# A change to a kernel

A Trainium2 kernel in raw Bass. Each change is traced through the code before it is run; then its result is given, and at the end why.

## The inputs

From the reference program:

~~~python
kernel_name = 'mk_sandwich_d1_jaxref_r8_cf1b76'
~~~

The reference program's inputs, by name, type and shape:

~~~text
L0_attn_x: float32 [16, 256, 256]
L0_attn_W_Q: float32 [16, 256, 128]
L0_attn_W_K: float32 [16, 256, 128]
L0_attn_W_V: float32 [16, 256, 128]
L0_attn_W_O: float32 [16, 128, 256]
L0_attn_b_Q: float32 [16, 128]
L0_attn_b_K: float32 [16, 128]
L0_attn_b_V: float32 [16, 128]
L0_attn_b_O: float32 [256]
L0_ffn_gate_W_packed: int32 [2048, 128]
L0_ffn_gate_scales: float32 [2048, 8]
L0_ffn_up_W_packed: int32 [2048, 128]
L0_ffn_up_scales: float32 [2048, 8]
L0_ffn_down_W_packed: int32 [256, 1024]
L0_ffn_down_scales: float32 [256, 64]
~~~

## The kernel

This version passes the check below. Parts that the changes do not touch are left out, as marked.

~~~python
import concourse.bass as bass
from concourse import mybir
from contextlib import ExitStack
F32 = mybir.dt.float32
F32R = mybir.dt.float32r
I32 = mybir.dt.int32
F16 = mybir.dt.float16
ALU = mybir.AluOpType
ACT = mybir.ActivationFunctionType
P = 128
D = 256
KT = D // P
HEADS = 16
E = 128
SEQ = 256
CHUNK = 512
TT = CHUNK // P
TOKENS = 16 * SEQ
NCH = TOKENS // CHUNK
HG = 4
EPS = 1e-5
MASKED = -100000.0 * float(E) ** 0.5
SCALE = float(E) ** -0.5
# ... lines 24 to 29 stand in the diff
    def __init__(self, sem, value=0):
        self.sem, self.value = sem, value
    def add(self, ins, by=1):
# ... lines 33 to 39 stand in the diff
        def sem(name):
            return ctx.enter_context(nc.semaphore(name))
        wq_p = [sb(f"wq_{s}", [P, HEADS, KT, E], F32R) for s in ("hi", "lo")]
# ... lines 43 to 49 stand in the diff
        bias_v = sb("bias_v", [P, HEADS])
        bias_o = sb("bias_o", [P, D])
        mask = sb("mask", [P, SEQ])
        ident = sb("ident", [P, P])
        power = sb("power", [P, TT])
        x_in = sb("x_in", [P, TT, D])
        x_res = sb("x_res", [P, TT, D])
        xn = sb("xn", [P, TT, D])
        xnT = [sb(f"xnT_{s}", [P, KT, CHUNK], F32R) for s in ("hi", "lo")]
# ... lines 59 to 67 stand in the diff
        stats = sb("stats", [P, TT, 6])
        mv = sb("mv", [P, TT, 2])
        var_eps = sb("var_eps", [P, TT])
        rstd = sb("rstd", [P, TT])
        token = sb("token", [P, 2])
        FB, UB = 3, 3
        fbank = [ctx.enter_context(nc.psum_tensor(f"fbank{i}", [P, 512], F32)) for i in range(FB)]
        ubank = [ctx.enter_context(nc.psum_tensor(f"ubank{i}", [P, 512], F32)) for i in range(UB)]
        obank = [ctx.enter_context(nc.psum_tensor(f"obank{i}", [P, 2, D], F32)) for i in range(2)]
# ... lines 77 to 82 stand in the diff
        s_res_used = sem("residual_added")
        s_stored = sem("x1_stored")
# ... lines 85 to 87 left out
        s_xn = sem("xn_ready")
# ... lines 89 to 98 left out
        s_out = sem("out_ready")
        s_out_used = sem("out_evacuated")
# ... lines 101 to 116 stand in the diff
        FULL0 = KT + 2
        def step_plan(j):
            plan = [("q", j + 1), ("k", j + 1)]
            if j == HEADS - 2:
                plan += [("xT", kt) for kt in range(KT)]
            plan += [("pT", j)]
            if j % HG == 0:
# ... lines 124 to 126 left out
            if j < HEADS - 1:
# ... lines 128 to 130 left out
        order = [(j, what) for j in range(HEADS) for what in step_plan(j)]
        place = {}
        for j, what in order:
            if what[0] in FULLS:
                group = j // HG if what[0] == "v" else 0
                place[what + (group,)] = len(place)
        assert len(place) == FPC
        def full_index(kind, n, group=0):
            return place[(kind, n, group)]
        block = ctx.enter_context(nc.Block())
# ... lines 141 to 175 stand in the diff
                if bias is None:
                    return act.activation(dst, bank, ACT.Copy)
                return act.activation(dst, bank, ACT.Identity, bias=bias)
            def full(n, dst, bank, bias=None):
                act.wait_ge(s_full, n + 1)
# ... lines 181 to 187 stand in the diff
                               scale=-1.0, accum_out=sums[i][b][:, 1:2]).then_inc(s_exp, 1)
            for kt in range(KT):
                full(kt, xnT[0][:, kt, :], fbank[kt % FB][:])
            act.wait_ge(s_bias, 64)
            full(KT, qT[0][0][:], fbank[KT % FB][:], bias_q[:, 0:1])
# ... lines 193 to 201 stand in the diff
                        n = c * FPC + (FULL0 + i)
                        h = m % HEADS
                        if kind == "q":
                            full(n, qT[h % 2][0][:], bank, bias_q[:, h:h + 1])
                        elif kind == "k":
                            full(n, kT[h % 2][0][:], bank, bias_k[:, h:h + 1])
                        elif kind == "v":
                            full(n, v[0][:, m, :], bank)
                        elif kind == "z":
# ... lines 211 to 213 left out
                    elif kind == "pT":
                        for b in range(2):
# ... lines 216 to 224 stand in the diff
                nc.tensor.matmul(out, a[0], b[0], start=start, stop=False, skip_group_check=skip)
                nc.tensor.matmul(out, a[0], b[1], start=False, stop=False, skip_group_check=skip)
                return nc.tensor.matmul(out, a[1], b[0], start=False, stop=stop,
                                        skip_group_check=skip)
            def bank_free(n):
                pe.wait_ge(s_lo, n - FB + 1)
            def project(n, bank, w, h, first):
                bank_free(n)
                for kt in range(KT):
                    last = three(bank, [p[:, h, kt, :] for p in w], [p[:, kt, :] for p in xnT],
                                 kt == 0, kt == KT - 1)
                last.then_inc(s_full, 1)
            def transpose_x(n, kt, bank):
                for t in range(TT):
                    last = nc.tensor.transpose(bank[:, t * P:(t + 1) * P],
                                               xn[:, t, kt * P:(kt + 1) * P], ident[:])
                last.then_inc(s_full, 1)
            def scores(i, b, bank):
                q, k = qT[i], kT[i]
                o = b * SEQ
                three(bank[:, 0:P], [p[:, o:o + P] for p in q], [p[:, o:o + P] for p in k],
                      True, True)
                three(bank[:, P:384], [p[:, o + P:o + SEQ] for p in q],
                      [p[:, o:o + SEQ] for p in k], True, True).then_inc(s_scores, 1)
            pe.wait_ge(s_const, 3)
            pe.wait_ge(s_xn, 1)
# ... lines 251 to 257 stand in the diff
                    bank_free(n)
                for kt in range(KT):
                    last = three(fbank[n % FB][:], [p[:, 0, kt, :] for p in w],
                                 [p[:, kt, :] for p in xnT], kt == 0, kt == KT - 1)
# ... lines 262 to 265 left out
            with pe.Fori(0, NCH) as c:
                base = c * FPC
                for j, what in order:
                    kind, m = what
                    if kind in FULLS:
                        i = full_index(kind, m, j // HG if kind == "v" else 0)
                        bank = fbank[(FULL0 + i) % FB]
                        n = base + (FULL0 + i)
# ... lines 274 to 280 stand in the diff
                    elif kind == "xT":
                        bank_free(n)
                        if m == 0:
                            pe.wait_ge(s_xn, c + 2)
# ... lines 285 to 291 stand in the diff
                                         [p[:, kt, m * P:(m + 1) * P] for p in xnT],
                                         [p[:, j:j + HG, kt, :] for p in wv_p],
                                         kt == 0, kt == KT - 1)
                        last.then_inc(s_full, 1)
                    elif kind == "scores":
                        pe.wait_ge(s_lo, base + (FULL0 + full_index("k", m) + 1))
                        for b in range(2):
                            u = 2 * m + b
                            if m == HEADS:
                                pe.wait_ge(s_pT_lo, c * UPC + (UPC - 1 + b))
                            elif u >= UB:
                                pe.wait_ge(s_pT_lo, c * UPC + (u - UB + 1))
                            scores(h % 2, b, ubank[(u % UPC) % UB])
                    elif kind == "pT":
# ... lines 306 to 312 stand in the diff
                            nc.tensor.transpose(bank[:, 2 * P:384], pr[:, 2 * P:384],
                                                ident[:]).then_inc(s_pT, 1)
                    elif kind == "z":
                        bank_free(n)
                        if m % HG == 0:
                            pe.wait_ge(s_lo, base + (FULL0 + full_index("v", TT - 1, m // HG) + 1))
                        e0 = (m % HG) * E
                        for b in range(2):
                            pe.wait_ge(s_pT_lo, c * UPC + (2 * m + b + 1))
                            o = b * SEQ
                            three(bank[:, o:o + SEQ], [p[:, 2 * b, e0:e0 + E] for p in v],
                                  [p[:, 0:SEQ] for p in pT[b]], True, False)
                            last = three(bank[:, o + P:o + SEQ],
                                         [p[:, 2 * b + 1, e0:e0 + E] for p in v],
                                         [p[:, SEQ:384] for p in pT[b]], False, True)
                        last.then_inc(s_full, 1)
                    elif kind == "out":
# ... lines 330 to 336 stand in the diff
                                         [p[:, m, :] for p in wo_p],
                                         m == 0 and t % 2 == 0, m == HEADS - 1, skip=True)
                        if m == HEADS - 1:
                            last.then_inc(s_out, 1)
        @block.vector
        def _(dve):
            chain = Tally(s_dve)
            def after(ins, loop=None):
                chain.add(ins)
                dve.wait_ge(s_dve, chain.value if loop is None else loop + chain.value)
            def full(n, dst, hi, bank, bias=None):
                dve.wait_ge(s_hi, n + 1)
                if bias is None:
                    ins = dve.tensor_tensor(dst, bank, hi.bitcast(F32), ALU.subtract)
                else:
                    ins = dve.scalar_tensor_tensor(dst, bank, bias, hi.bitcast(F32),
                                                   ALU.add, ALU.subtract)
                ins.then_inc(s_lo, 1)
            def mask_scores(u, i, b, bank):
                dve.wait_ge(s_scores, u + 1)
# ... lines 357 to 363 stand in the diff
            def normalise(u, i, b, loop):
# ... lines 365 to 371 stand in the diff
                for i in (t, t + 1):
                    last = dve.bn_stats(stats[:, i, :], src[:, i, :])
                after(last, loop)
# ... lines 375 to 379 left out
            def standardise(dst, src, t):
# ... lines 381 to 384 left out
            def finish_x1(part, c, loop):
# ... lines 386 to 392 left out
                elif part == 4:
                    dve.wait_ge(s_xres, c * 16 + 16)
                    dve.tensor_tensor(xn[:], xn[:], x_res[:], ALU.add).then_inc(s_res_used, 1)
            def norm_next_x(part, c, loop):
                if part in (0, 1):
                    dve.wait_ge(s_x, c * 16 + 32)
                    stats_of(x_in, 2 * part, loop)
                    if part == 1:
                        moments()
                elif part in (2, 3):
                    dve.wait_ge(s_rstd, c * 2 + 3)
                    dve.wait_ge(s_stored, c * 16 + 16)
# ... lines 405 to 410 stand in the diff
                stats_of(x_in, t, None)
            moments()
            dve.wait_ge(s_rstd, 1)
            for t in (0, 2):
                last = standardise(xn, x_in, t)
            last.then_inc(s_xn, 1)
            for kt in range(KT):
                full(kt, xnT[1][:, kt, :], xnT[0][:, kt, :], fbank[kt % FB][:])
            dve.wait_ge(s_bias, 64)
            full(KT, qT[0][1][:], qT[0][0][:], fbank[KT % FB][:], bias_q[:, 0:1])
            full(KT + 1, kT[0][1][:], kT[0][0][:], fbank[(KT + 1) % FB][:], bias_k[:, 0:1])
            dve.wait_ge(s_const, 3)
            for b in range(2):
# ... lines 424 to 430 stand in the diff
                loop = c * per_step
                for j, what in order:
                    kind, m = what
                    h = m % HEADS
                    if kind in FULLS:
                        i = full_index(kind, m, j // HG if kind == "v" else 0)
# ... lines 437 to 440 left out
                        elif kind == "k":
                            full(n, kT[h % 2][1][:], kT[h % 2][0][:], bank, bias_k[:, h:h + 1])
                        elif kind == "v":
                            full(n, v[1][:, m, :], v[0][:, m, :], bank)
                        elif kind == "z":
                            full(n, zT[1][:], zT[0][:], bank, bias_v[:, h:h + 1])
                            if j < 5:
# ... lines 448 to 453 stand in the diff
                        for b in range(2):
                            u = 2 * m + b
                            dve.wait_ge(s_pT_hi, c * UPC + (u + 1))
                            dve.tensor_tensor(pT[b][1][:], ubank[u % UB][:, 0:384],
                                              pT[b][0][:].bitcast(F32),
                                              ALU.subtract).then_inc(s_pT_lo, 1)
                    elif kind == "scores":
# ... lines 461 to 476 left out
        def _(pool):
# ... lines 478 to 483 left out
            pool.affine_select(out=mask[:, P:SEQ], in_=mask[:, P:SEQ], compare_op=ALU.is_ge,
# ... lines 485 to 488 left out
            def roots(count, loop):
                pool.wait_ge(s_var, count)
                pool.sem_inc(s_pool_held, 1)
                chain.add(pool.tensor_scalar(var_eps[:], mv[:, :, 1], EPS, 1.0, ALU.add, ALU.mult))
# ... lines 493 to 533 stand in the diff
        x_res = sb("x1_res", [P, TT, D])
        xn = sb("x1n", [P, TT, D])
        y = sb("y", [P, TT, D])
        xnT = [sb(f"x1nT_{s}", [P, KT, CHUNK], F32R) for s in ("hi", "lo")]
        sq = [sb(f"sq{i}", [P, CHUNK]) for i in range(2)]
        th = [sb(f"th{i}", [P, CHUNK]) for i in range(2)]
        act_v = [sb(f"inter{i}", [P, CHUNK]) for i in range(2)]
        iT = [[sb(f"iT{i}_{s}", [P, CHUNK], F32R) for s in ("hi", "lo")] for i in range(4)]
# ... lines 542 to 545 left out
        token = sb("token2", [P, 2])
# ... lines 547 to 561 stand in the diff
        s_rstd = sem("rstd2_ready")
        s_xn = sem("x1n_ready")
# ... lines 564 to 573 left out
        s_down = sem("down_ready")
# ... lines 575 to 591 stand in the diff
            if j == NT - 2:
                return [("xT", 0), ("down", j), ("gu", j + 2)]
            return [("gu", j + 2), ("down", j)]
        order = [(j, what) for j in range(NT) for what in plan(j)]
        block = ctx.enter_context(nc.Block())
# ... lines 597 to 610 stand in the diff
                if c is NCH - 1:
                    sp.dma_start(x_in[:], x1_v[:, 0:TT, :]).then_inc(s_x, 16)
                else:
                    sp.dma_start(x_in[:], x1_v[:, bass.ds((c + 1) * TT, TT), :]).then_inc(s_x, 16)
            def finish(c):
                sp.wait_ge(s_y, c + 1)
                sp.dma_start(out_v[:, bass.ds((c - 1) * TT, TT), :], y[:]).then_inc(s_stored, 16)
            def residual(c):
                sp.dma_start(x_res[:], x1_v[:, bass.ds(c * TT, TT), :]).then_inc(s_xres, 16)
            look_ahead(0)
            sp.wait_ge(s_y, 1)
# ... lines 622 to 630 left out
            sp.wait_ge(s_stored, 16 + NCH * 16)
        @block.scalar
        def _(act):
            def x_hi(kt, count):
                act.wait_ge(s_xT, count)
                act.activation(xnT[0][:, kt, :], (gbank, hbank)[kt][2][:],
                               ACT.Copy).then_inc(s_xT_hi, 1)
            def square(n, j):
                act.wait_ge(s_gu, n + 1)
                act.activation(sq[j % 2][:], gbank[slot(j)][:], ACT.Square).then_inc(s_sq, 1)
            def tanh(n, j):
                act.wait_ge(s_arg, n + 1)
                act.activation(th[j % 2][:], th[j % 2][:], ACT.Tanh,
                               scale=GELU_C * GELU_A).then_inc(s_tanh, 1)
# ... lines 645 to 655 stand in the diff
            tanh(0, 0)
# ... lines 657 to 659 left out
            with act.Fori(0, NCH) as c:
                base = c * NT
                for j, (kind, m) in order:
                    if kind == "xT":
                        for kt in range(KT):
                            x_hi(kt, c * KT + (KT + kt + 1))
# ... lines 666 to 669 left out
                act.wait_ge(s_stored, c * 16 + 16)
# ... lines 671 to 675 left out
        def _(pe):
            def three(out, a, b, start, stop, skip=False):
                nc.tensor.matmul(out, a[0], b[0], start=start, stop=False, skip_group_check=skip)
                nc.tensor.matmul(out, a[0], b[1], start=False, stop=False, skip_group_check=skip)
                return nc.tensor.matmul(out, a[1], b[0], start=False, stop=stop,
                                        skip_group_check=skip)
            def transpose_x(count):
                pe.wait_ge(s_xn, count)
                for kt in range(KT):
                    bank = (gbank, hbank)[kt][2]
                    for t in range(TT):
                        last = nc.tensor.transpose(bank[:, t * P:(t + 1) * P],
                                                   xn[:, t, kt:D:KT], ident[:])
# ... lines 689 to 703 stand in the diff
                base = c * NT
                for j, (kind, m) in order:
                    if kind == "xT":
                        pe.wait_ge(s_inter, base + (m + NT - 1))
                        transpose_x(c + 2)
                    elif kind == "gu":
                        if m == NT:
                            pe.wait_ge(s_xT_lo, c * KT + 2 * KT)
                            pe.wait_ge(s_inter, base + NT)
                        elif 3 <= m < NT:
                            pe.wait_ge(s_inter, base + (m - 2))
                        gate_up(m)
                    else:
                        pe.wait_ge(s_iT_hi, base + (m + 1))
                        pe.wait_ge(s_iT_lo, base + (m + 1))
# ... lines 719 to 727 stand in the diff
        @block.vector
        def _(dve):
            chain = Tally(s_dve)
            def after(ins, loop=None):
                chain.add(ins)
                dve.wait_ge(s_dve, chain.value if loop is None else loop + chain.value)
            def stats_of(src, t, loop):
                for i in (t, t + 1):
                    last = dve.bn_stats(stats[:, i, :], src[:, i, :])
                after(last, loop)
# ... lines 738 to 747 left out
            def finish_y(part, c, loop):
# ... lines 749 to 756 left out
                else:
                    t = 2 * (part - 4)
                    dve.wait_ge(s_xres, c * 16 + 16)
# ... lines 760 to 763 left out
            def norm_next_x(part, c, loop):
                if part in (0, 1):
                    dve.wait_ge(s_x, c * 16 + 32)
# ... lines 767 to 769 left out
                elif part in (2, 3):
                    dve.wait_ge(s_rstd, c * 2 + 3)
                    last = standardise(xn, x_in, 2 * (part - 2))
                    if part == 3:
                        last.then_inc(s_xn, 1)
            def x_lo(kt, count):
                dve.wait_ge(s_xT_hi, count)
                dve.tensor_tensor(xnT[1][:, kt, :], (gbank, hbank)[kt][2][:],
                                  xnT[0][:, kt, :].bitcast(F32), ALU.subtract).then_inc(s_xT_lo, 1)
            def argument(n, j):
                dve.wait_ge(s_sq, n + 1)
                dve.scalar_tensor_tensor(th[j % 2][:], sq[j % 2][:], 1.0 / GELU_A,
                                         gbank[slot(j)][:], ALU.add, ALU.mult).then_inc(s_arg, 1)
            def gated(n, j, loop):
                dve.wait_ge(s_tanh, n + 1)
                after(dve.scalar_tensor_tensor(act_v[j % 2][:], th[j % 2][:], 1.0,
                                               gbank[slot(j)][:], ALU.add, ALU.mult), loop)
# ... lines 787 to 814 stand in the diff
            dve.wait_ge(s_rstd, 1)
            for t in (0, 2):
                last = standardise(xn, x_in, t)
            last.then_inc(s_xn, 1)
            for kt in range(KT):
                x_lo(kt, kt + 1)
# ... lines 821 to 823 left out
            per_step = NT + 6
            start = chain.value
            with dve.Fori(0, NCH) as c:
                base = c * NT
                loop = c * per_step
# ... lines 829 to 845 left out
        def _(pool):
            pool.memset(power[:], -0.5).then_inc(s_pool, 1)
            pool.memset(ident[:], 0.0).then_inc(s_const, 1)
            pool.memset(token[:, 1:2], 0.0).then_inc(s_stored, 16)
# ... lines 850 to 853 left out
            def roots(count, loop):
                pool.wait_ge(s_var, count)
                pool.sem_inc(s_pool_held, 1)
                chain.add(pool.tensor_scalar(var_eps[:], mv[:, :, 1], EPS, 1.0, ALU.add, ALU.mult))
                pool.wait_ge(s_pool, chain.value if loop is None else loop + chain.value)
                pool.tensor_tensor(rstd[:], var_eps[:], power[:], ALU.pow).then_inc(s_rstd, 1)
            def inter_lo(n, j):
# ... lines 861 to 872 stand in the diff
                base = c * NT
                for j, (kind, m) in order:
                    if kind == "gu":
                        inter_lo(base + (m - 1), m - 1)
                        if j == 1:
                            roots(c * 2 + 2, c * 2)
# ... lines 879 to 919 stand in the diff
~~~

## The check

Each version is built for the chip and then run in the instruction-level simulator with its race detector on. The run must end, and the outputs must be finite and agree with the reference within bounds. A version can fail by a data race, a semaphore race, a deadlock, NaN or inf, wrong values, a read of memory that it has not written, or a refusal by the build. The simulator fills memory that was never written with NaN and refuses most reads of bytes that still belong to an earlier tile.

## Change 1, to the kernel above

~~~diff
--- before.py
+++ after.py
@@ -24,6 +24,8 @@
 MLP = 2048
 NT = MLP // P
 BLK = 32
+PIECES = 3 * NT
+PPS = PIECES // NCH
 GELU_C = 0.7978845608028654
 GELU_A = 0.044715
 class Tally:
@@ -33,7 +35,11 @@
         ins.then_inc(self.sem, by)
         self.value += by
         return self.value
-def attention_phase(nc, x_v, wq, wk, wv, wo, bq, bk, bv, bo, x1_v):
+PAIRS = [pair for h in range(0, HEADS, HG) for pair in (
+    (("q", h), ("k", h)), (("v", h), ("v", h + 1)), (("v", h + 2), ("v", h + 3)),
+    (("q", h + 1), ("k", h + 1)), (("o", h), ("o", h + 1)), (("q", h + 2), ("k", h + 2)),
+    (("q", h + 3), ("k", h + 3)), (("o", h + 2), ("o", h + 3)))]
+def attention_phase(nc, x_v, w_pairs, bq, bk, bv, bo, words_v, scales_v, x1_v, w4_v):
     with ExitStack() as ctx:
         def sb(name, shape, dt=F32):
             return ctx.enter_context(nc.sbuf_tensor(name, shape, dt))
@@ -43,7 +49,7 @@
         wk_p = [sb(f"wk_{s}", [P, HEADS, KT, E], F32R) for s in ("hi", "lo")]
         wv_p = [sb(f"wv_{s}", [P, HEADS, KT, E], F32R) for s in ("hi", "lo")]
         wo_p = [sb(f"wo_{s}", [P, HEADS, D], F32R) for s in ("hi", "lo")]
-        RAW = 3
+        RAW = 2
         raw = sb("w_raw", [P, RAW, 2, D])
         bias_q = sb("bias_q", [P, HEADS])
         bias_k = sb("bias_k", [P, HEADS])
@@ -59,9 +65,14 @@
         qT = [[sb(f"qT{i}_{s}", [P, CHUNK], F32R) for s in ("hi", "lo")] for i in range(2)]
         kT = [[sb(f"kT{i}_{s}", [P, CHUNK], F32R) for s in ("hi", "lo")] for i in range(2)]
         v = [sb(f"v_{s}", [P, TT, HG * E], F32R) for s in ("hi", "lo")]
-        probs = [[sb(f"probs{i}{b}", [P, 384]) for b in range(2)] for i in range(2)]
+        probs = [sb(f"probs{b}", [P, 384]) for b in range(2)]
         pT = [[sb(f"pT{b}_{s}", [P, 384], F32R) for s in ("hi", "lo")] for b in range(2)]
         zT = [sb(f"zT_{s}", [P, CHUNK], F32R) for s in ("hi", "lo")]
+        words = sb("words", [P, P], I32)
+        spread = sb("spread", [P, P], I32)
+        scale = sb("scale", [P, P])
+        w4 = sb("w4", [P, 2, P])
+        w4_p = [[sb(f"w4_{i}{s}", [P, 2, P], F32R) for s in ("hi", "lo")] for i in range(2)]
         nmax = [[sb(f"nmax{i}{b}", [P, 2]) for b in range(2)] for i in range(2)]
         sums = [[sb(f"sums{i}{b}", [P, 2]) for b in range(2)] for i in range(2)]
         rsum = [sb(f"rsum{b}", [P, 2]) for b in range(2)]
@@ -77,6 +88,11 @@
         s_w = [sem(f"w_loaded{i}") for i in range(RAW)]
         s_w_split = sem("w_split")
         s_bias = sem("bias_loaded")
+        s_words = sem("words_loaded")
+        s_w4 = sem("w4_dequantised")
+        s_w4_hi = sem("w4_hi")
+        s_w4_lo = sem("w4_lo")
+        s_w4_stored = sem("w4_stored")
         s_const = sem("const_ready")
         s_x = sem("x_loaded")
         s_xres = sem("x_res_loaded")
@@ -101,16 +117,11 @@
         s_dve_held = sem("dve_held")
         s_pool_held = sem("pool_held")
         s_dve = sem("dve_chain")
-        pairs = []
-        for h in range(0, HEADS, HG):
-            pairs += [((wq, wq_p, h), (wk, wk_p, h)), ((wv, wv_p, h), (wv, wv_p, h + 1)),
-                      ((wv, wv_p, h + 2), (wv, wv_p, h + 3)),
-                      ((wq, wq_p, h + 1), (wk, wk_p, h + 1)), ((wo, wo_p, h), (wo, wo_p, h + 1)),
-                      ((wq, wq_p, h + 2), (wk, wk_p, h + 2)),
-                      ((wq, wq_p, h + 3), (wk, wk_p, h + 3)),
-                      ((wo, wo_p, h + 2), (wo, wo_p, h + 3))]
-        def split_count(w, h):
-            return 1 + [any(m[0] is w and m[2] == h for m in pair) for pair in pairs].index(True)
+        parts_of = {"q": wq_p, "k": wk_p, "v": wv_p, "o": wo_p}
+        def split_count(kind, h):
+            return 1 + [(kind, h) in pair for pair in PAIRS].index(True)
+        W4_SLOTS = [5, 6, 7, 11, 12, 13]
+        assert len(W4_SLOTS) == PPS
         FPC = 2 * HEADS + HEADS + (HEADS // HG) * TT + KT
         assert FPC % FB == 0
         UPC = 2 * HEADS
@@ -141,35 +152,15 @@
         @block.sync
         def _(sp):
             sp.dma_start(x_in[:], x_v[:, 0:TT, :]).then_inc(s_x, 16)
-            for n, pair in enumerate(pairs):
+            for n in range(len(PAIRS)):
                 if n >= RAW:
                     sp.wait_ge(s_w_split, n - RAW + 1)
-                for i, (w, _, h) in enumerate(pair):
-                    if w is wo:
-                        dst, src = raw[:, n % RAW, i, :], w[h, :, :]
-                    else:
-                        dst = raw[:, n % RAW, i, :].rearrange("p (k e) -> p k e", k=KT)
-                        src = w[h, :, :].rearrange("(k p) e -> p k e", p=P)
-                    sp.dma_start(dst, src).then_inc(s_w[n % RAW], 16)
+                sp.dma_start(raw[:, n % RAW], w_pairs[n]).then_inc(s_w[n % RAW], 16)
                 if n == RAW - 1:
-                    sp.dma_start(bias_o[:], bo.partition_broadcast(P)).then_inc(s_bias, 16)
                     for dst, src in ((bias_q, bq), (bias_k, bk), (bias_v, bv)):
                         sp.dma_start(dst[:], src[:, :]).then_inc(s_bias, 16)
-            sp.dma_start(x_res[:], x_v[:, 0:TT, :]).then_inc(s_xres, 16)
-            def finish(c):
-                sp.wait_ge(s_res_used, c + 1)
-                sp.dma_start(x1_v[:, bass.ds(c * TT, TT), :], xn[:]).then_inc(s_stored, 16)
-            with sp.Fori(0, NCH - 1) as c:
-                sp.wait_ge(s_xn, c + 1)
-                sp.dma_start(x_in[:], x_v[:, bass.ds((c + 1) * TT, TT), :]).then_inc(s_x, 16)
-                finish(c)
-                sp.dma_start(x_res[:], x_v[:, bass.ds(c * TT, TT), :]).then_inc(s_xres, 16)
-            sp.wait_ge(s_xn, NCH)
-            sp.dma_start(x_in[:], x_v[:, 0:TT, :]).then_inc(s_x, 16)
-            finish(NCH - 1)
-            sp.dma_start(x_res[:], x_v[:, bass.ds((NCH - 1) * TT, TT), :]).then_inc(s_xres, 16)
-            finish(NCH)
-            sp.wait_ge(s_stored, (NCH + 1) * 16)
+                    sp.dma_start(bias_o[:], bo.partition_broadcast(P)).then_inc(s_bias, 16)
+                    sp.dma_start(x_res[:], x_v[:, 0:TT, :]).then_inc(s_xres, 16)
         @block.scalar
         def _(act):
             def split_hi(dst, bank, bias=None):
@@ -181,7 +172,7 @@
                 split_hi(dst, bank, bias).then_inc(s_hi, 1)
             def exps(u, i, b):
                 act.wait_ge(s_masked, u + 1)
-                pr = probs[i][b]
+                pr = probs[b]
                 act.activation(pr[:, 0:P], pr[:, 0:P], ACT.Exp, bias=nmax[i][b][:, 0:1],
                                scale=-1.0, accum_out=sums[i][b][:, 0:1])
                 act.activation(pr[:, P:384], pr[:, P:384], ACT.Exp, bias=nmax[i][b][:, 1:2],
@@ -193,9 +184,33 @@
             full(KT + 1, kT[0][0][:], fbank[(KT + 1) % FB][:], bias_k[:, 0:1])
             for b in range(2):
                 exps(b, 0, b)
+            def finish(c):
+                act.wait_ge(s_res_used, c + 1)
+                act.dma_start(x1_v[:, bass.ds(c * TT, TT), :], xn[:]).then_inc(s_stored, 16)
+            def w4_store(n, k):
+                act.wait_ge(s_w4_lo, n + 2)
+                for part in range(2):
+                    act.dma_start(w4_v[part][:, bass.ds(n, 1)],
+                                  w4_p[k % 2][part][:].bitcast(F32).unsqueeze(1)).then_inc(s_w4_stored, 16)
+            def w4_hi(n, k):
+                act.wait_ge(s_w4, n + 1)
+                act.wait_ge(s_w4_stored, n * 32 + 32)
+                act.activation(w4_p[k % 2][0][:], w4[:], ACT.Copy).then_inc(s_w4_hi, 1)
+            def w4_load(n):
+                act.dma_start(words[:], words_v[:, bass.ds(n * P, P)]).then_inc(s_words, 16)
+                act.dma_start(scale[:], scales_v[:, bass.ds(n * P, P)].unsqueeze(1).broadcast_to(
+                    [P // 16, 16, P])).then_inc(s_words, 16)
             with act.Fori(0, NCH) as c:
                 for j, what in order:
                     kind, m = what
+                    if kind == "q" and j == 0:
+                        act.wait_ge(s_xn, c + 1)
+                        act.dma_start(x_in[:],
+                                      x_v[:, bass.ds((c + 1) * TT, TT), :]).then_inc(s_x, 16)
+                    if kind == "q" and j == 6:
+                        finish(c)
+                        act.dma_start(x_res[:],
+                                      x_v[:, bass.ds(c * TT, TT), :]).then_inc(s_xres, 16)
                     if kind in FULLS:
                         i = full_index(kind, m, j // HG if kind == "v" else 0)
                         bank = fbank[(FULL0 + i) % FB][:]
@@ -216,9 +231,21 @@
                             u = 2 * m + b
                             act.wait_ge(s_pT, c * UPC + (u + 1))
                             split_hi(pT[b][0][:], ubank[u % UB][:, 0:384]).then_inc(s_pT_hi, 1)
+                        for k, at in enumerate(W4_SLOTS):
+                            if j == at + 2:
+                                w4_store(c * PPS + k, k)
+                        for k, at in enumerate(W4_SLOTS):
+                            if j == at + 1:
+                                w4_hi(c * PPS + k, k)
+                        for k, at in enumerate(W4_SLOTS):
+                            if j == at:
+                                w4_load(c * PPS + k)
                     elif kind == "scores":
                         for b in range(2):
                             exps(c * UPC + (2 * m + b), m % 2, b)
+            finish(NCH)
+            act.wait_ge(s_stored, (NCH + 1) * 16)
+            act.wait_ge(s_w4_stored, (PIECES + 2 - 1) * 32)
         @block.tensor
         def _(pe):
             def three(out, a, b, start, stop, skip=False):
@@ -251,7 +278,7 @@
             for kt in range(KT):
                 transpose_x(kt, kt, fbank[kt % FB])
             pe.wait_ge(s_lo, KT)
-            pe.wait_ge(s_w_split, split_count(wk, 0))
+            pe.wait_ge(s_w_split, split_count("k", 0))
             for m, w in ((0, wq_p), (1, wk_p)):
                 n = KT + m
                 if n >= FB:
@@ -274,7 +301,7 @@
                     h = m % HEADS
                     if kind in ("q", "k"):
                         if kind == "q" and m < HEADS:
-                            pe.wait_ge(s_w_split, split_count(wk, m))
+                            pe.wait_ge(s_w_split, split_count("k", m))
                         if kind == "q" and m == HEADS:
                             pe.wait_ge(s_lo, base + (FULL0 + full_index("xT", KT - 1) + 1))
                         project(n, bank[:], wq_p if kind == "q" else wk_p, h, False)
@@ -285,7 +312,7 @@
                         transpose_x(n, m, bank)
                     elif kind == "v":
                         if m == 0:
-                            pe.wait_ge(s_w_split, split_count(wv, j + HG - 1))
+                            pe.wait_ge(s_w_split, split_count("v", j + HG - 1))
                         bank_free(n)
                         for kt in range(KT):
                             last = three(bank[:].rearrange("p (h e) -> p h e", h=HG),
@@ -306,7 +333,7 @@
                         for b in range(2):
                             u = 2 * m + b
                             bank = ubank[u % UB]
-                            pr = probs[m % 2][b]
+                            pr = probs[b]
                             pe.wait_ge(s_probs, c * UPC + (u + 1))
                             nc.tensor.transpose(bank[:, 0:P], pr[:, 0:P], ident[:])
                             nc.tensor.transpose(bank[:, P:2 * P], pr[:, P:2 * P], ident[:])
@@ -330,7 +357,7 @@
                         pe.wait_ge(s_lo, base + (FULL0 + full_index("z", m) + 1))
                         if m == 0:
                             pe.wait_ge(s_out_used, c + 1)
-                        pe.wait_ge(s_w_split, split_count(wo, m))
+                        pe.wait_ge(s_w_split, split_count("o", m))
                         for t in range(TT):
                             last = three(obank[t // 2][:, t % 2, :],
                                          [p[:, t * P:(t + 1) * P] for p in zT],
@@ -357,7 +384,7 @@
                 dve.sem_inc(s_dve_held, 1)
                 for lo, hi, part in ((0, P, 0), (P, 384, 1)):
                     last = dve.tensor_tensor_reduce(
-                        out=probs[i][b][:, lo:hi], in0=bank[:, lo:hi],
+                        out=probs[b][:, lo:hi], in0=bank[:, lo:hi],
                         in1=mask[:, SEQ - (hi - lo):SEQ], scale=-SCALE, scalar=3.0e38,
                         op0=ALU.add, op1=ALU.min, accum_out=nmax[i][b][:, part:part + 1])
                 last.then_inc(s_masked, 1)
@@ -365,7 +392,7 @@
                 dve.wait_ge(s_exp, u + 1)
                 after(dve.reciprocal(rsum[b][:], sums[i][b][:]), loop)
                 for lo, hi, part in ((0, P, 0), (P, 384, 1)):
-                    last = dve.tensor_scalar_mul(probs[i][b][:, lo:hi], probs[i][b][:, lo:hi],
+                    last = dve.tensor_scalar_mul(probs[b][:, lo:hi], probs[b][:, lo:hi],
                                                  rsum[b][:, part:part + 1])
                 last.then_inc(s_probs, 1)
             def stats_of(src, t, loop):
@@ -405,6 +432,23 @@
                     last = standardise(xn, x_in, 2 * (part - 2))
                     if part == 3:
                         last.then_inc(s_xn, 1)
+            def dequantise(n, loop):
+                dve.wait_ge(s_words, n * 32 + 32)
+                after(dve.tensor_scalar(spread[:], words[:], 0xF0, 12, ALU.bitwise_and,
+                                        ALU.logical_shift_left), loop)
+                after(dve.scalar_tensor_tensor(spread[:], words[:], 0xF, spread[:],
+                                               ALU.bitwise_and, ALU.bitwise_or), loop)
+                dve.tensor_scalar(words[:], spread[:], 0x80008, 12, ALU.bitwise_and,
+                                  ALU.logical_shift_left)
+                after(dve.tensor_scalar(spread[:], spread[:], 0x70007, 9, ALU.bitwise_and,
+                                        ALU.logical_shift_left), loop)
+                after(dve.tensor_tensor(spread[:], spread[:], words[:], ALU.bitwise_or), loop)
+                dve.wait_ge(s_w4_lo, n + 1)
+                pair = spread[:].bitcast(F16).rearrange("p (w r) -> p r w", r=2)
+                for r in range(2):
+                    last = dve.scalar_tensor_tensor(w4[:, r, :], pair[:, r, :], 16384.0,
+                                                    scale[:], ALU.mult, ALU.mult)
+                last.then_inc(s_w4, 1)
             dve.memset(token[:, 0:1], 0.0).then_inc(s_out_used, 1)
             dve.wait_ge(s_x, 16)
             for t in (0, 2):
@@ -424,7 +468,7 @@
                 mask_scores(b, 0, b, ubank[b])
             for b in range(2):
                 normalise(b, 0, b, None)
-            per_step = 2 * HEADS + 6
+            per_step = 2 * HEADS + 6 + 4 * PPS
             start = chain.value
             with dve.Fori(0, NCH) as c:
                 base = c * FPC
@@ -448,6 +492,9 @@
                                 finish_x1(j, c, loop)
                             elif 8 <= j < 12:
                                 norm_next_x(j - 8, c, loop)
+                            for k, at in enumerate(W4_SLOTS):
+                                if j == at:
+                                    dequantise(c * PPS + k, loop)
                         else:
                             full(n, xnT[1][:, m, :], xnT[0][:, m, :], bank)
                     elif kind == "pT":
@@ -493,41 +540,51 @@
                 pool.wait_ge(s_pool, chain.value if loop is None else loop + chain.value)
                 pool.tensor_tensor(rstd[:], var_eps[:], power[:], ALU.pow).then_inc(s_rstd, 1)
             roots(1, None)
-            for n, pair in enumerate(pairs):
-                pool.wait_ge(s_w[n % RAW], 32 * (n // RAW + 1))
+            def w4_lo(n, k):
+                pool.wait_ge(s_w4_hi, n + 1)
+                pool.tensor_tensor(w4_p[k % 2][1][:], w4[:], w4_p[k % 2][0][:].bitcast(F32),
+                                   ALU.subtract).then_inc(s_w4_lo, 1)
+            pool.memset(token[:, 0:1], 0.0).then_inc(s_w4_lo, 1)
+            pool.memset(token[:, 1:2], 0.0).then_inc(s_w4_stored, 32)
+            for n, pair in enumerate(PAIRS):
+                pool.wait_ge(s_w[n % RAW], 16 * (n // RAW + 1))
                 views = []
-                for i, (w, parts, h) in enumerate(pair):
+                for i, (kind, h) in enumerate(pair):
                     src = raw[:, n % RAW, i, :]
-                    if w is not wo:
+                    if kind != "o":
                         src = src.rearrange("p (k e) -> p k e", k=KT)
-                    views.append((src, parts[0][:, h], parts[1][:, h]))
+                    views.append((src, parts_of[kind][0][:, h], parts_of[kind][1][:, h]))
                 for src, hi, lo in views:
                     chain.add(pool.tensor_copy(hi, src))
                 pool.wait_ge(s_pool, chain.value)
                 for src, hi, lo in views:
                     last = pool.tensor_tensor(lo, src, hi.bitcast(F32), ALU.subtract)
                 last.then_inc(s_w_split, 1)
-            with pool.Fori(0, NCH) as c:
-                roots(c * 2 + 2, c * 2)
-                roots(c * 2 + 3, c * 2)
-            roots(NCH * 2 + 2, NCH * 2 - 2)
-def mlp_phase(nc, x1_v, packed, scales, out_v):
+                if n == len(PAIRS) // 4 - 1:
+                    roots(2, None)
+                elif n == len(PAIRS) // 2 - 1:
+                    w4_lo(0, 0)
+                elif n == 3 * len(PAIRS) // 4 - 1:
+                    w4_lo(1, 1)
+                    w4_lo(2, 2)
+                    roots(3, None)
+            for k in range(3, PPS):
+                w4_lo(k, k)
+            with pool.Fori(1, NCH) as c:
+                roots(c * 2 + 2, (c - 1) * 2)
+                for k in range(3):
+                    w4_lo(c * PPS + k, k)
+                roots(c * 2 + 3, (c - 1) * 2)
+                for k in range(3, PPS):
+                    w4_lo(c * PPS + k, k)
+            roots(NCH * 2 + 2, (NCH - 2) * 2)
+def mlp_phase(nc, x1_v, w4_v, out_v):
     with ExitStack() as ctx:
         def sb(name, shape, dt=F32):
             return ctx.enter_context(nc.sbuf_tensor(name, shape, dt))
         def sem(name):
             return ctx.enter_context(nc.semaphore(name))
-        wg_p = [sb(f"wg_{s}", [P, KT, MLP], F32R) for s in ("hi", "lo")]
-        wu_p = [sb(f"wu_{s}", [P, KT, MLP], F32R) for s in ("hi", "lo")]
-        wd_p = [sb(f"wd_{s}", [P, NT, D], F32R) for s in ("hi", "lo")]
-        WORDS = MLP * D // 2 // P
-        PW = 512
-        words = [sb(f"words{i}", [P, PW], I32) for i in range(3)]
-        scale = [sb(f"scale{i}", [P, PW]) for i in range(3)]
-        spread = sb("spread", [P, PW], I32)
-        signs = sb("signs", [P, PW], I32)
-        codes = sb("codes", [P, PW], I32)
-        wfull = [sb(f"wfull{i}", [P, 2, PW]) for i in range(2)]
+        w4 = [sb(f"w4all_{s}", [P, PIECES, 2, P], F32R) for s in ("hi", "lo")]
         ident = sb("ident2", [P, P])
         power = sb("power2", [P, TT])
         x_in = sb("x1_in", [P, TT, D])
@@ -547,15 +604,12 @@
         gbank = [ctx.enter_context(nc.psum_tensor(f"gbank{i}", [P, 512], F32)) for i in range(3)]
         hbank = [ctx.enter_context(nc.psum_tensor(f"hbank{i}", [P, 512], F32)) for i in range(3)]
         obank = [ctx.enter_context(nc.psum_tensor(f"dbank{i}", [P, 2, D], F32)) for i in range(2)]
-        s_words = [sem(f"words_loaded{i}") for i in range(3)]
+        s_w4 = [sem(f"w4_loaded{q}") for q in range(NT // 2)]
         s_const = sem("const2_ready")
         s_pool = sem("pool2_chain")
         s_dve = sem("dve2_chain")
         s_dve_held = sem("dve2_held")
         s_pool_held = sem("pool2_held")
-        s_wfull = sem("weights_dequantised")
-        s_w_hi = sem("weights_hi")
-        s_w_lo = sem("weights_lo")
         s_x = sem("x1_loaded")
         s_xres = sem("x1_res_loaded")
         s_var = sem("variance2_ready")
@@ -575,17 +629,6 @@
         s_down_used = sem("down_evacuated")
         s_y = sem("y_ready")
         s_stored = sem("out_stored")
-        pieces = [(m, i) for i in range(WORDS // PW) for m in range(3)]
-        def parts(n):
-            m, i = pieces[n]
-            if m < 2:
-                return [[p[:, r, i * PW:(i + 1) * PW] for p in (wg_p, wu_p)[m]]
-                        for r in range(2)]
-            pairs = PW // D
-            return [[p[:, 2 * pairs * i + r:2 * pairs * (i + 1):2, :] for p in wd_p]
-                    for r in range(2)]
-        def like(src, dst):
-            return src if len(dst.shape) == 2 else src.rearrange("p (t h) -> p t h", h=D)
         def slot(j):
             return (j % NT) % 3
         def plan(j):
@@ -597,14 +640,10 @@
         @block.sync
         def _(sp):
             sp.dma_start(x_in[:], x1_v[:, 0:TT, :]).then_inc(s_x, 16)
-            for n, (m, i) in enumerate(pieces):
-                if n >= 3:
-                    sp.wait_ge(s_wfull, n - 2)
-                sp.dma_start(words[n % 3][:],
-                             packed[m][:, i * PW:(i + 1) * PW]).then_inc(s_words[n % 3], 16)
-                sp.dma_start(scale[n % 3][:],
-                             scales[m][:, i * PW:(i + 1) * PW].unsqueeze(1).broadcast_to(
-                                 [P // 16, 16, PW])).then_inc(s_words[n % 3], 16)
+            for q in range(NT // 2):
+                for part in range(2):
+                    sp.dma_start(w4[part][:, q * 6:q * 6 + 6].bitcast(F32), w4_v[part][:, q * 6:q * 6 + 6]
+                                 ).then_inc(s_w4[q], 16)
             sp.dma_start(x_res[:], x1_v[:, 0:TT, :]).then_inc(s_xres, 16)
             def look_ahead(c):
                 sp.wait_ge(s_xn, c + 1)
@@ -645,11 +684,6 @@
             def inter_hi(n, j):
                 act.wait_ge(s_inter, n + 1)
                 act.activation(iT[j % 4][0][:], act_v[j % 2][:], ACT.Copy).then_inc(s_iT_hi, 1)
-            for n in range(len(pieces)):
-                act.wait_ge(s_wfull, n + 1)
-                for r, dst in enumerate(parts(n)):
-                    last = act.activation(dst[0], like(wfull[n % 2][:, r, :], dst[0]), ACT.Copy)
-                last.then_inc(s_w_hi, 1)
             for kt in range(KT):
                 x_hi(kt, kt + 1)
             square(0, 0)
@@ -689,15 +723,17 @@
                     last.then_inc(s_xT, 1)
             def gate_up(j):
                 i = j % NT
-                for w, banks in ((wg_p, gbank), (wu_p, hbank)):
+                if i % 2 == 0:
+                    pe.wait_ge(s_w4[i // 2], 32)
+                for up, banks in ((0, gbank), (1, hbank)):
                     for kt in range(KT):
-                        last = three(banks[slot(j)][:], [p[:, kt, i * P:(i + 1) * P] for p in w],
+                        n = 6 * (i // 2) + 2 * (i % 2) + up
+                        last = three(banks[slot(j)][:], [p[:, n, kt, :] for p in w4],
                                      [p[:, kt, :] for p in xnT], kt == 0, kt == KT - 1)
                 last.then_inc(s_gu, 1)
             pe.wait_ge(s_const, 2)
             transpose_x(1)
             pe.wait_ge(s_xT_lo, KT)
-            pe.wait_ge(s_w_lo, len(pieces))
             gate_up(0)
             gate_up(1)
             with pe.Fori(0, NCH) as c:
@@ -719,9 +755,10 @@
                         if m == 0:
                             pe.wait_ge(s_down_used, c + 1)
                         for t in range(TT):
-                            last = three(obank[t // 2][:, t % 2, :],
-                                         [p[:, t * P:(t + 1) * P] for p in iT[m % 4]],
-                                         [p[:, m, :] for p in wd_p],
+                            out = obank[t // 2][:, t % 2, :].rearrange("p (h e) -> p h e", e=P)
+                            n = 6 * (m // 2) + 4
+                            last = three(out, [p[:, t * P:(t + 1) * P] for p in iT[m % 4]],
+                                         [p[:, n:n + 2, m % 2, :] for p in w4],
                                          m == 0 and t % 2 == 0, m == NT - 1, skip=True)
                         if m == NT - 1:
                             last.then_inc(s_down, 1)
@@ -787,28 +824,6 @@
                 dve.scalar_tensor_tensor(act_v[j % 2][:], act_v[j % 2][:], 0.5,
                                          hbank[slot(j)][:], ALU.mult, ALU.mult).then_inc(s_inter, 1)
             dve.memset(y[:], 0.0).then_inc(s_down_used, 1)
-            def dequantise(n):
-                w = words[n % 3][:]
-                dve.wait_ge(s_words[n % 3], 32 * (n // 3 + 1))
-                if n >= 2:
-                    dve.wait_ge(s_w_lo, n - 1)
-                after(dve.tensor_scalar(spread[:], w, 0xF0, 12, ALU.bitwise_and,
-                                        ALU.logical_shift_left))
-                after(dve.scalar_tensor_tensor(spread[:], w, 0xF, spread[:], ALU.bitwise_and,
-                                               ALU.bitwise_or))
-                dve.tensor_scalar(signs[:], spread[:], 0x80008, 12, ALU.bitwise_and,
-                                  ALU.logical_shift_left)
-                after(dve.tensor_scalar(codes[:], spread[:], 0x70007, 9, ALU.bitwise_and,
-                                        ALU.logical_shift_left))
-                after(dve.tensor_tensor(codes[:], codes[:], signs[:], ALU.bitwise_or))
-                pair = codes[:].bitcast(F16).rearrange("p (w r) -> p r w", r=2)
-                for r in range(2):
-                    last = dve.scalar_tensor_tensor(wfull[n % 2][:, r, :], pair[:, r, :], 16384.0,
-                                                    scale[n % 3][:], ALU.mult, ALU.mult)
-                last.then_inc(s_wfull, 1)
-            for n in range(len(pieces)):
-                dequantise(n)
-            dve.wait_ge(s_x, 16)
             for t in (0, 2):
                 stats_of(x_in, t, None)
             moments()
@@ -861,12 +876,6 @@
                 pool.wait_ge(s_iT_hi, n + 1)
                 pool.tensor_tensor(iT[j % 4][1][:], act_v[j % 2][:], iT[j % 4][0][:].bitcast(F32),
                                    ALU.subtract).then_inc(s_iT_lo, 1)
-            for n in range(len(pieces)):
-                pool.wait_ge(s_w_hi, n + 1)
-                for r, dst in enumerate(parts(n)):
-                    last = pool.tensor_tensor(dst[1], like(wfull[n % 2][:, r, :], dst[1]),
-                                              dst[0].bitcast(F32), ALU.subtract)
-                last.then_inc(s_w_lo, 1)
             roots(1, None)
             inter_lo(0, 0)
             with pool.Fori(0, NCH) as c:
@@ -879,41 +888,48 @@
                         elif j == 8:
                             roots(c * 2 + 3, c * 2)
             roots(NCH * 2 + 2, NCH * 2 - 2)
-def block_kernel(nc, x, wq, wk, wv, wo, bq, bk, bv, bo, packed, scales, out):
+def block_kernel(nc, x, w_pairs, bq, bk, bv, bo, words, scales, out):
     x_v = x.rearrange("b (t p) d -> p (b t) d", p=P)
     out_v = out.rearrange("b (t p) d -> p (b t) d", p=P)
     x1 = nc.dram_tensor("x1_scratch", (TOKENS + CHUNK, D), F32, kind="Internal").ap()
     x1_v = x1.rearrange("(t p) d -> p t d", p=P)
-    attention_phase(nc, x_v, wq, wk, wv, wo, bq, bk, bv, bo, x1_v)
-    mlp_phase(nc, x1_v[:, TT:, :], packed, scales, out_v)
-_INS = ["L0_attn_x", "L0_attn_W_Q", "L0_attn_W_K", "L0_attn_W_V", "L0_attn_W_O",
-        "L0_attn_b_Q", "L0_attn_b_K", "L0_attn_b_V", "L0_attn_b_O",
-        "L0_ffn_gate_W_packed", "L0_ffn_gate_scales", "L0_ffn_up_W_packed", "L0_ffn_up_scales",
-        "L0_ffn_down_W_packed", "L0_ffn_down_scales"]
+    w4_v = [nc.dram_tensor(f"w4_{s}_scratch", (P, PIECES, 2, P), F32, kind="Internal").ap()
+            for s in ("hi", "lo")]
+    attention_phase(nc, x_v, w_pairs, bq, bk, bv, bo, words, scales, x1_v, w4_v)
+    mlp_phase(nc, x1_v[:, TT:, :], w4_v, out_v)
 def kernel(**inputs):
     import numpy as _np
     import concourse.bacc as _bacc
     from concourse import mybir as _mybir
     from concourse.bass_utils import run_bass_kernel_spmd as _run
     nc = _bacc.Bacc("TRN2", target_bir_lowering=False, num_devices=1)
-    laid = {name: _np.asarray(inputs[name]) for name in _INS}
-    for name in ("L0_attn_b_Q", "L0_attn_b_K", "L0_attn_b_V"):
-        laid[name] = laid[name].T
-    tiles = _np.arange(MLP).reshape(MLP // (2 * P), P, 2).transpose(0, 2, 1).reshape(MLP)
-    for name in ("L0_ffn_gate_W_packed", "L0_ffn_gate_scales",
-                 "L0_ffn_up_W_packed", "L0_ffn_up_scales"):
-        laid[name] = laid[name][tiles].T
-    for name in ("L0_ffn_down_W_packed", "L0_ffn_down_scales"):
-        w = laid[name]
-        groups = MLP // (2 * P)
-        laid[name] = w.reshape(D, groups, -1).transpose(2, 1, 0).reshape(-1, groups * D)
+    given = {name.removeprefix("L0_"): _np.asarray(a) for name, a in inputs.items()}
+    heads = {kind: given[f"attn_W_{kind.upper()}"] for kind in "qkvo"}
+    for kind in "qkv":
+        heads[kind] = heads[kind].reshape(HEADS, KT, P, E).transpose(0, 2, 1, 3)
+    pairs = _np.stack([_np.stack([heads[kind][h].reshape(P, D) for kind, h in pair], axis=1)
+                       for pair in PAIRS])
+    q = NT // 2
+    def columns(kind):
+        gate, up = (given[f"ffn_{m}_{kind}"].reshape(q, P, 2, -1).transpose(3, 0, 2, 1)
+                    for m in ("gate", "up"))
+        down = given[f"ffn_down_{kind}"].reshape(2, P, q, -1).transpose(3, 2, 0, 1)
+        gate_up = _np.stack([gate, up], axis=3).reshape(gate.shape[0], q, 4, P)
+        return _np.concatenate([gate_up, down], axis=2).reshape(gate.shape[0], PIECES * P)
+    laid = {
+        "x": _np.concatenate([given["attn_x"], given["attn_x"][:CHUNK // SEQ]]),
+        "w_pairs": pairs,
+        "b_Q": given["attn_b_Q"].T, "b_K": given["attn_b_K"].T, "b_V": given["attn_b_V"].T,
+        "b_O": given["attn_b_O"],
+        "words": columns("W_packed"), "scales": columns("scales"),
+    }
     arrays, aps = {}, []
-    for name in _INS:
-        a = _np.ascontiguousarray(laid[name])
+    for name, a in laid.items():
+        a = _np.ascontiguousarray(a)
         arrays[f"in_{name}"] = a
         aps.append(nc.dram_tensor(f"in_{name}", a.shape, _mybir.dt.from_np(a.dtype),
                                   kind="ExternalInput").ap())
     out = nc.dram_tensor("out_0", (16, SEQ, D), _mybir.dt.float32, kind="ExternalOutput").ap()
-    block_kernel(nc, *aps[:9], [aps[9], aps[11], aps[13]], [aps[10], aps[12], aps[14]], out)
+    block_kernel(nc, *aps, out)
     r = _run(nc, [arrays], core_ids=[0])
     return r.results[0]["out_0"]
~~~

### Trace

1. The hunks in order:
- Constants: `PIECES = 48`, `PPS = 6`, table `PAIRS`.
- Attention SBUF: `RAW` 3 to 2, one `probs` per `b`, new `words`, `spread`, `scale`, `w4`, `w4_p`.
- Semaphores `s_words`, `s_w4`, `s_w4_hi`, `s_w4_lo`, `s_w4_stored`.
- `split_count` by name; `W4_SLOTS`.
- SP: one DMA per pair; the x and x1 traffic after the first `x_in` and `x_res` loads leaves it.
- ACT: takes `finish`, the `x_in` and `x_res` loads, `w4_load`, `w4_hi`, `w4_store`.
- PE: `probs[b]`, new split counts.
- DVE: `dequantise` in attention, `per_step` plus 24.
- Pool: `w4_lo`, roots among the splits, loop from 1.
- MLP: one `w4` in hi and lo, `s_w4[q]`, the dequantising removed from SP, ACT, DVE and Pool, new matmul slices.
- Host: new layouts, padded x, two DRAM scratches.

2. Attention SBUF in bytes per partition. Weights 131072, raw 4096, x_in/x_res/xn 12288, xnT 8192, qT 8192, kT 8192, v 16384, probs 3072, pT 6144, zT 4096, words/spread/scale 1536, w4 1024, w4_p 4096, mask 1024, ident 512, biases 1216, small ones 264. The sum is 211400. The Trainium skill's SBUF page gives about 208 KiB usable. It fits, with about 1,400 bytes over for padding. The MLP's `w4` is 2 × 48 × 256 × 4 = 98304, less than what it replaces.

3. Raw ring. Slot n % 2 is refilled after `sp.wait_ge(s_w_split, n - RAW + 1)`: pair 2 waits for 1, pair 31 for 30. Pool waits `16 * (n // RAW + 1)`, one DMA per slot use, and at most one is in flight per semaphore. `s_bias` reaches 48 + 16 = 64, as awaited.

4. Does a single `probs[b]` get overwritten while PE still transposes head j? `mask_scores` waits `s_scores >= u + 1`. PE issues the scores of head j+1; the lines of `step_plan` after `plan += [("pT", j)]` are left out, but they append after it. Matmuls complete in program order by the Trainium skill's TensorE page, so that increment follows the transposes. ACT's exp is before DVE's `normalise` by `s_exp`. Closed by `dve.wait_ge(s_scores, u + 1)`.

5. x traffic on ACT. At c = 0, j = 0 it waits `s_xn >= 1` and loads block 4..7; at c = 7 it reads blocks 32..35, which exist because x gained `CHUNK // SEQ` = 2 sequences. `finish(c)` at j = 6 waits `s_res_used >= c + 1`, incremented in DVE's part 4 at j = 4, so no cycle. Stores: 8 in the loop and one after, 144 = `(NCH + 1) * 16`. `s_xres`: 16 at first plus 8 × 16 = 144, what c = 8 awaits. `norm_next_x` at c = 0 awaits 16, after `finish(0)`.

6. Pieces. For n = 0: load at pT j = 5, dequantise at z j = 5, hi at pT j = 6, store at pT j = 7. For n = 1: hi(0) stands before load(1) in step 6, and hi(0) waited `s_w4 >= 1`, after the last reads of `words` and `scale`. `dequantise(1)` waits `s_w4_lo >= 2`: one from the memset, one from lo(0), so `w4` is free. `w4_hi(n)` waits `n * 32 + 32`: 32 from the memset and all n earlier stores, each issued before it, so only full totals are awaited. The last wait is 49 × 32, equal to 32 + 48 × 32.

7. Chain inside `dequantise`: four `after` calls, 4 × 6 = 24, matching `per_step`. The unchained write to `words` is followed in the FIFO by a chained instruction. That one writes `spread` in place while the former reads `spread`; the Trainium skill's VectorE page says a next op that is held waits for the pipe, so the earlier reads lead. The read-after-write hazards do have waits.

8. Pool's place in the order. `roots(2)` follows 8 splits; DVE's variance at j = 1 would need q2/k2, split 6 (`finish_x1`'s early parts are left out; even j = 2 needs only 7). `w4_lo(0)` follows 16 splits; hi(0) at j = 6 needs k7, split 15. lo(1), lo(2) and `roots(3)` follow 24; hi(2) at j = 8 needs k9 and part 1 at j = 9 needs k10, all at most 22. lo(3) onward follow all 32. The loop from 1 runs 7 times: the static chain holds one trip, and the remaining 6 × 2 = 12 is `(NCH - 2) * 2`. No cycle.

9. Do two engines write `token[:, 0:1]`? DVE's memset increments `s_out_used`, Pool's new one increments `s_w4_lo`. Pool's stands after `roots(1, None)`, which waits `s_var >= 1`, and DVE makes that after its memset in its queue. Closed by `pool.wait_ge(s_var, count)`.

10. Layout. Gate and up give index 6q + 2·parity + up, as `gate_up` reads it with `n = 6 * (i // 2) + 2 * (i % 2) + up`. Byte p holds d = 2p + r, matching `xn[:, t, kt:D:KT]`. Down gives 6q + 4 + half with nibble m % 2, read by `p[:, n:n + 2, m % 2, :]`, 256 output columns. Scales have 8 rows for 16 partitions each. The values agree.

11. MLP weights. SP fills q with two DMAs on `s_w4[q]`; PE waits 32 at even i before reading those pieces, and down(m) uses the same q later. ACT's closing `act.wait_ge(s_w4_stored, (PIECES + 2 - 1) * 32)` puts the DRAM writes first.

12. Waits that went with the removed MLP blocks. The `s_wfull`, `s_w_hi` and `s_w_lo` waits all concern removed buffers. The DVE hunk also deletes `dve.wait_ge(s_x, 16)`, which stood after the dequantise loop. What now orders DVE's first read of `x_in`?
- Writer: `sp.dma_start(x_in[:], x1_v[:, 0:TT, :]).then_inc(s_x, 16)`.
- Reader: after `dve.memset(y[:], 0.0).then_inc(s_down_used, 1)` comes directly `for t in (0, 2): stats_of(x_in, t, None)`.
- `stats_of` is printed whole: `last = dve.bn_stats(stats[:, i, :], src[:, i, :])` and then `after(last, loop)`, whose wait is on `s_dve` alone.

Could another engine's wait carry it? The next DVE wait outside the chain is `dve.wait_ge(s_rstd, 1)`, which itself depends on these statistics. The only other visible `s_x` wait, `c * 16 + 32`, is in `norm_next_x` inside the later loop. A barrier between phases cannot help, because the DMA is issued inside this phase. Nothing orders the pair.

13. Timing does not save it either. The memset covers 1024 elements, about 1 µs, while a DMA's fixed cost is about 2 µs by the Trainium skill's DMA page. `bn_stats` can read bytes left by attention's weights, and the detector sees an unordered write and read on any schedule.

14. Weighing. Attention's new protocol closes everywhere it was followed; its riskiest part, the single `probs`, is held by `s_scores`. The missing `s_x` wait at the start of the MLP is certain on every schedule. Wrong statistics or NaN would be consequences of it, later than the race itself. The forecast is a data race on `x1_in` between SP's DMA and VectorE's `bn_stats`.

Verdict before the run: it fails with a data race (chance of passing: 4 in 100).

### Result

The version read memory that it had not written, or went out of bounds.

~~~text
RuntimeError: Attempt to read data for sbuf tensor x1_in (id: 72) accessed memory that's potentially conflicting with
  - wo_hi (line 45, 
~~~

## Trying a fix

Step 12 found this fault. The message's read of `x1_in` (id 72), "potentially conflicting with" attention's `wo_hi` (line 45; the list is cut there), is the first `bn_stats` meeting bytes that SP's `x_in` DMA has not yet claimed. The wait on `s_x` for 16 has to return before it.

~~~diff
--- before.py
+++ after.py
@@ -825,4 +825,5 @@
                                          hbank[slot(j)][:], ALU.mult, ALU.mult).then_inc(s_inter, 1)
             dve.memset(y[:], 0.0).then_inc(s_down_used, 1)
+            dve.wait_ge(s_x, 16)
             for t in (0, 2):
                 stats_of(x_in, t, None)
~~~

SP issues the `x_in` load first in its MLP block and waits on nothing before it, so `dve.wait_ge(s_x, 16)` is met and the statistics follow the whole load. No space or chain count changes; later waits on `s_x` start at 32. The remaining risk is a fault that the first hid in the later MLP: the run evidently got through attention, but the weight waits `s_w4[q]`, the slices and the final values are untested. Chance of passing: 82 in 100.

The patched version passed the check.

The pass confirms that the missing `s_x` wait was the fault; the patched version was not run on a chip. The patch cures it: VectorE now starts its statistics after the whole load, which gives up no valid overlap and no part of the change. The wait could also stand before `dve.memset(y[:], 0.0)`, but would then hold back that memset for nothing. With one hunk in the patch, the run tested it alone.

## Why change 1 failed

The rule comes from the check's text: most reads of bytes that still belong to an earlier tensor are refused. Before the change, the wait for 16 on `s_x`, placed after the dequantise loop, held back the first statistics. The loop's removal did not make it spare. A chip would be harmed too (not run): the Trainium skill's DMA page says data has landed only at the full increment.

The trace in hindsight. Steps 12 and 13 found the deleted wait and the unordered pair. Step 13 then wrote "the detector sees an unordered write and read on any schedule", and step 14 took a race report for granted. Neither asked which check meets the early read first. Step 13 itself said that `bn_stats` could read bytes left by attention's weights. If SBUF is handed out in declaration order (likely), `w4all` takes 98304 bytes per partition, as much as `wq`, `wk` and `wv` took, so adding up the first MLP tensors would have put `x1_in` inside attention's output weights. That points to the refusal of an earlier tensor's bytes.

Step 7 leans on a held instruction. Under the VectorE page's model these operands, all starting at partition 0, give no hold by start quadrant, so that reason fails. What stands is that the patched version keeps the same lines and passed the check. The space sum of 211400 bytes and the counts in steps 3, 5, 6 and 8 recount correctly.

To carry over. When a block of work is removed from one engine's stream, check whether a wait beside it also guarded code that stays, such as the next block's first read of a DMA destination. If that buffer reuses an earlier phase's space and nothing has yet landed in it, expect this simulator's refusal of stale bytes as the first failure.
